# A change to a kernel

A Trainium2 kernel in raw Bass. Each change is traced through the code before it is run; then its result is given, and at the end why.

## The kernel

This version passes the check below. Parts that the changes do not touch are left out, as marked.

~~~python
from contextlib import ExitStack
import concourse.bass as bass
from concourse import mybir
F32 = mybir.dt.float32
F32R = mybir.dt.float32r
BF16 = mybir.dt.bfloat16
I32 = mybir.dt.int32
ALU = mybir.AluOpType
ACT = mybir.ActivationFunctionType
AX_X = mybir.AxisListType.X
P = 128
B, T, D = 4, 512, 128
NT = B * T // P
TPB = T // P
LN_EPS = 1e-5
PHASES = [0, 1, 2, 3, 4, 5, 6, 7]
class Core:
    def __init__(self, nc, ctx):
# ... lines 19 to 21 left out
        self.xn = self.sb("xn", [P, NT, D])
        self.xnT = self.sb("xnT", [D, B * T])
        self.ident = self.sb("ident", [P, P])
        self.ident16 = self.sb("ident16", [P, P], BF16)
        self.eps = self.sb("eps", [P, 1])
        self.bank = [ctx.enter_context(nc.psum_tensor(f"bank{i}", [P, 512], F32)) for i in range(8)]
    def sb(self, name, shape, dt=F32, ctx=None):
        return (ctx or self.ctx).enter_context(self.nc.sbuf_tensor(name, shape, dt))
    def sem(self, name):
        s = self.nc.alloc_semaphore(name=name)
        self.own.append(s)
        return s
# ... lines 34 to 37 left out
class Link:
    def __init__(self, eng, sem, waited=None):
        self.eng, self.sem, self.n, self.base, self.waited = eng, sem, 0, 0, waited
    def __call__(self, ins):
        ins.then_inc(self.sem, 1)
        self.n += 1
        self.eng.wait_ge(self.sem, self.base + self.n)
        if self.waited is not None:
            self.eng.sem_inc(self.waited, 1)
    def start(self, i, per):
        self.first, self.n, self.base = self.n, 0, self.n + i * per
    def end(self, per, passes):
        assert self.n == per, (self.n, per)
        self.n, self.base = self.first + per * passes, 0
def bcast(ap, *dims):
    return bass.AP(ap.tensor, ap.offset, [ap.ap[0], *dims])
class Norm:
    def __init__(self, k, tag, ctx):
# ... lines 56 to 64 left out
        self.turned = k.sem(f"{tag}_turned")
        self.xnT_ready = k.sem(f"{tag}_xnT_ready")
    def statistics(self, dve, link, src):
        for j in range(NT):
            last = dve.bn_stats(self.stats[:, j, :], src[:, j, :])
# ... lines 70 to 73 left out
        dve.tensor_scalar(self.vare[:], self.mv[:, :, 1], LN_EPS, None, ALU.add).then_inc(self.var_ready, 1)
# ... lines 75 to 81 left out
    def normalise(self, dve, link):
        k = self.k
        dve.wait_ge(self.std_ready, 1)
        link(dve.reciprocal(self.rstd[:], self.std[:]))
        for j in range(NT):
            dve.tensor_scalar(k.xn[:, j, :], k.x[:, j, :], self.mv[:, j, 0:1], self.rstd[:, j:j + 1],
                              ALU.subtract, ALU.mult).then_inc(self.xn_ready, 1)
    def tensor(self, pe, src=None, ready=None):
        k = self.k
        src = k.xn if src is None else src
        ready = self.xn_ready if ready is None else ready
        for g in range(B):
            pe.wait_ge(ready, 4 * (g + 1))
            for j in range(4):
                last = pe.transpose(k.bank[g][:, j * P:(j + 1) * P], src[:, 4 * g + j, :], k.ident[:])
            last.then_inc(self.turned, 1)
    def scalar_copy(self, act):
        k = self.k
        for g in range(B):
            act.wait_ge(self.turned, g + 1)
            act.activation(k.xnT[:, g * T:(g + 1) * T], k.bank[g][:], ACT.Copy).then_inc(self.xnT_ready, 1)
def layer_attention(k, tag, w_qkv, b_qkv, w_out, b_out, w1_rpe, b1_rpe, w2_rpe, b2_rpe):
# ... lines 104 to 123 stand in the diff
            return k.sb(f"{tag}_{name}", shape, dt, ctx)
        def sem(name):
            return k.sem(f"{tag}_{name}")
        norm = Norm(k, tag, ctx)
        wqkv = sb("wqkv", [D, 3 * D])
        wout = sb("wout", [D, D])
        bqkv = sb("bqkv", [P, 3 * D])
        bout = sb("bout", [P, D])
        w1c = sb("w1c", [HID, 1])
# ... lines 133 to 169 stand in the diff
            sp.dma_start(w1c[:], w1_rpe.rearrange("a h -> h a"), allow_slow_non_contiguous=True).then_inc(loaded_r, 16)
            sp.dma_start(b1c[:], b1_rpe.rearrange("(h a) -> h a", a=1)).then_inc(loaded_r, 16)
            sp.dma_start(w2[:], w2_rpe).then_inc(loaded_r, 16)
            sp.dma_start(b2c[:], b2_rpe.rearrange("(h a) -> h a", a=1)).then_inc(loaded_r, 16)
            sp.dma_start(wqkv[:], w_qkv).then_inc(loaded_w, 16)
            sp.dma_start(bqkv[:], b_qkv.partition_broadcast(P)).then_inc(loaded_w, 16)
            sp.dma_start(wout[:], w_out).then_inc(loaded_w, 16)
# ... lines 177 to 292 stand in the diff
            for t in range(NT):
                dve.wait_ge(qkv_done, t + 1)
                ps = k.bank[4 + t % 4]
                dve.tensor_tensor(v[:, t, :], ps[:, 2 * D:3 * D], bqkv[:, 2 * D:3 * D], ALU.add)
                if t == 0:
# ... lines 298 to 334 stand in the diff
                xb = k.x[:, g * TPB:(g + 1) * TPB, :].rearrange("p j d -> p (j d)")
                dve.tensor_tensor(xb, xb, k.bank[4 + g][:], ALU.add).then_inc(added, 1)
        @block.tensor
        def _(pe):
            pe.wait_ge(act_order, 1)
# ... lines 340 to 407 stand in the diff
                last.then_inc(o_turned, 1)
            for g in range(B):
                pe.wait_ge(oT_ready, g + 1)
                for j in range(TPB):
                    last = pe.matmul(k.bank[4 + g][:, j * D:(j + 1) * D], oT[:, (g * TPB + j) * P:(g * TPB + j + 1) * P], wout[:], start=True, stop=True)
                last.then_inc(projected, 1)
def layer_moe_experts(k, tag, gate_w, w1, w2):
    nc = k.nc
    E, F = w1.shape[0], w1.shape[2]
    CAP = int(2.0 * T / E)
    FT = F // P
    OUT_BANKS = (6, 7, 3, 4)
    R = B * E
    assert CAP == P and CAP % 8 == 0 and E % 2 == 0 and FT == B
    with ExitStack() as ctx:
        def sb(name, shape, dt=F32):
            return k.sb(f"{tag}_{name}", shape, dt, ctx)
        def sem(name):
            return k.sem(f"{tag}_{name}")
# ... lines 427 to 432 left out
        table = sb("table", [P, 1])
# ... lines 434 to 436 left out
        rows = sb("rows", [R, 2, T])
# ... lines 438 to 441 left out
        slot = sb("slot", [R, T])
        slots = sb("slots", [P, E, NT])
# ... lines 444 to 446 left out
        left = sb("left", [P, NT, D])
        pick = sb("pick", [P, 2, NT, P], BF16)
        own = sb("own", [P, 2, NT])
        place = sb("place", [P, B, T])
# ... lines 451 to 455 left out
        loaded_w = [sem("loaded_w0"), sem("loaded_w1")]
        order, pool_order, number_made = sem("order"), sem("pool_order"), sem("number_made")
        gwT_turned, gwT_ready, logits_ready = sem("gwT_turned"), sem("gwT_ready"), sem("logits_ready")
        shifted, exped, probs_ready = sem("shifted"), sem("exped"), sem("probs_ready")
# ... lines 460 to 463 left out
        turned, place_ready, gate_ready = sem("pturned"), sem("place_ready"), sem("gate_ready")
# ... lines 465 to 467 left out
        def _(sp):
            sp.dma_start(gw[:], gate_w).then_inc(loaded_gw, 16)
            sp.sem_inc(w_used, 2)
            with sp.Fori(0, E // 2) as i:
                for s in range(2):
                    sp.wait_ge(w_used, i * 2 + s + 1)
                    sp.dma_start(w1s[:, s, :], w1[bass.ds(i * 2 + s, 1), :, :].rearrange("e d f -> d (e f)")).then_inc(loaded_w[s], 16)
                    sp.dma_start(w2s[:, s, :, :], w2[bass.ds(i * 2 + s, 1), :, :].rearrange("e (t p) d -> p (e t) d", p=P))\
                        .then_inc(loaded_w[s], 16)
        @block.gpsimd
        def _(pool):
            k.clear_past()
            pool.iota(number[:], [[1, P]], base=0, channel_multiplier=0, allow_small_or_imprecise_dtypes=True).then_inc(number_made, 1)
            pool.memset(ones[:], 1.0).then_inc(number_made, 1)
            pool.wait_ge(number_made, 2)
            pool.sem_inc(pick_used, 2)
            for i in range(2):
                pool.wait_ge(part_made, i + 1)
                pool.tensor_tensor(left[:], k.xn[:] if i == 0 else left[:], xpart[:, i, :, :], ALU.subtract).then_inc(part_taken, 1)
            pool.wait_ge(slots_ready, 1)
            with pool.Fori(0, E // 2) as i:
                for s in range(2):
                    pool.wait_ge(pick_used, i * 2 + s + 1)
                    pool.tensor_copy(own[:, s, :], slots[:, bass.ds(i * 2 + s, 1), :].rearrange("p e j -> p (e j)")).then_inc(own_ready, 1)
                    pool.wait_ge(own_ready, i * 2 + s + 1)
                    pool.sem_inc(own_seen, 1)
# ... lines 494 to 498 left out
        def _(act):
# ... lines 500 to 502 left out
            act.activation(xpart[:, 0, :, :], k.xn[:], ACT.Copy).then_inc(part_made, 1)
            act.wait_ge(shifted, 1)
            act.activation(probs[:], probs[:], ACT.Exp).then_inc(exped, 1)
            for i in range(2):
                act.wait_ge(part_taken, i + 1)
                act.activation(xpart[:, i + 1, :, :], left[:], ACT.Copy).then_inc(part_made, 1)
            act.activation(table[:], k.eps[:], ACT.Gelu)
            with act.Fori(0, E // 2) as i:
                for s in range(2):
# ... lines 512 to 514 left out
                    act.activation(xin[:], k.bank[0][:], ACT.Copy).then_inc(xin_copied, 1)
# ... lines 516 to 521 left out
        def _(dve):
            link = Link(dve, order)
            dve.sem_inc(gelu_done, 2)
            dve.sem_inc(out_added, B)
            dve.sem_inc(h_ready, 1)
            dve.sem_inc(y_done, 1)
            dve.sem_inc(y_ready, 1)
            dve.sem_inc(place_ready, 2)
# ... lines 530 to 535 left out
            dve.tensor_tensor(probs[:], logits, bcast(lmax[:, 0:1], (1, NT), (0, E)), ALU.subtract).then_inc(shifted, 1)
            dve.wait_ge(exped, 1)
            link(dve.tensor_reduce(psum_e[:], probs[:], AX_X, ALU.add))
            link(dve.reciprocal(prec[:], psum_e[:]))
            link(dve.tensor_tensor(probs[:], probs[:], bcast(prec[:, 0:1], (1, NT), (0, E)), ALU.mult))
# ... lines 541 to 543 left out
            link(dve.tensor_copy(rows[:, 0, :], k.bank[6][0:R, :]))
            for r in range(CAP // 8):
                link(dve.max(best[:], rows[:, r % 2, :]))
# ... lines 547 to 574 left out
        def _(pe):
# ... lines 576 to 604 left out
            def turn(e, s, n):
# ... lines 606 to 653 left out
def layer_linear_attention(k, tag, Wq, Wk, Wv, Wo, bo, gamma, beta):
    nc = k.nc
    with ExitStack() as ctx:
        def sb(name, shape, dt=F32):
            return k.sb(f"{tag}_{name}", shape, dt, ctx)
        def sem(name):
            return k.sem(f"{tag}_{name}")
# ... lines 661 to 683 left out
        loaded_w = sem("loaded_w")
        order, pool_order = sem("order"), sem("pool_order")
# ... lines 686 to 806 left out
def layer_scan(k, tag, w_in, conv_w, conv_b, w_xproj, w_dt, b_dt, A_log, Dskip, w_out, ln_g, ln_b):
    nc = k.nc
    DI, N = A_log.shape
# ... lines 810 to 814 left out
    with ExitStack() as ctx:
        def sb(name, shape, dt=F32):
            return k.sb(f"{tag}_{name}", shape, dt, ctx)
        def sem(name):
            return k.sem(f"{tag}_{name}")
# ... lines 820 to 846 left out
        loaded_w = sem("loaded_w")
        order, pool_order, act_order, waited = sem("order"), sem("pool_order"), sem("act_order"), sem("waited")
# ... lines 849 to 870 left out
        def _(pool):
# ... lines 872 to 875 left out
            for part in range(3):
                link(pool.affine_select(out=spread[:], in_=spread[:], compare_op=ALU.not_equal, fill=1.0, base=-2 * N * part,
                                        pattern=[[-1, 2 * N], [0, P]], channel_multiplier=1))
# ... lines 879 to 1079 left out
def layer_moe_tokens(k, tag, gate_weight, gate_bias, w_gate, w_up, w_down, s_gate, s_up, s_down, a_gate, a_up, a_down):
    nc = k.nc
    E, I = w_gate.shape[0], w_gate.shape[2]
    L, AI = a_gate.shape[0], a_gate.shape[2]
    SI = s_gate.shape[1]
    NG, TOPK, SCALE, ALPHA = 4, 6, 0.2, 0.1
# ... lines 1086 to 1092 left out
    STK = 3 * E + L
    with ExitStack() as ctx:
        def sb(name, shape, dt=F32):
            return k.sb(f"{tag}_{name}", shape, dt, ctx)
        def sem(name):
            return k.sem(f"{tag}_{name}")
# ... lines 1099 to 1111 left out
        score = sb("score", [P, NT, E])
# ... lines 1113 to 1133 left out
        rest = sb("rest", [P, NT, E])
        stack = sb("stack", [P, NT, STK], BF16)
# ... lines 1136 to 1142 left out
        loaded_gw, loaded_early, loaded_in, loaded_w = sem("loaded_gw"), sem("loaded_early"), sem("loaded_in"), sem("loaded_w")
        x_high_ready, x_low_ready, high_ready, low_ready = sem("x_high_ready"), sem("x_low_ready"), sem("high_ready"), sem("low_ready")
        early_done, early_kept, early_spread = sem("early_done"), sem("early_kept"), sem("early_spread")
        order, spread_made = sem("order"), sem("spread_made")
# ... lines 1147 to 1167 left out
        def _(pool):
# ... lines 1169 to 1174 left out
            for part in range(3):
                v = spread[:, 0:ET * P].rearrange("r (e i) -> r e i", i=I)
                link(pool.affine_select(out=v, in_=v, compare_op=ALU.not_equal, fill=1.0, base=-E * part,
                                        pattern=[[-1, E], [0, I]], channel_multiplier=1))
            v = spread[:, ET * P:].rearrange("r (e i) -> r e i", i=AI)
            link(pool.affine_select(out=v, in_=v, compare_op=ALU.not_equal, fill=1.0, base=-3 * E,
                                    pattern=[[-1, L], [0, AI]], channel_multiplier=1))
# ... lines 1182 to 1370 left out
def layer_delta(k, tag, Wq, Wk, Wv, Wb, conv_q, conv_k, conv_v, g, Wo):
    nc = k.nc
    H = Wb.shape[1]
    HD = D // H
    TAPS = conv_q.shape[2]
    CH = 64
    NCH = T // CH
    LEVELS = CH.bit_length() - 1
    with ExitStack() as ctx:
        def sb(name, shape, dt=F32):
            return k.sb(f"{tag}_{name}", shape, dt, ctx)
        def sem(name):
            return k.sem(f"{tag}_{name}")
# ... lines 1384 to 1413 left out
        qk = sb("qk", [P, B, NCH, B])
# ... lines 1415 to 1419 left out
        loaded_w = sem("loaded_w")
        order, pool_order = sem("order"), sem("pool_order")
# ... lines 1422 to 1427 left out
        cT_ready, x_done, x_ready, y_done, yT_done, m_ready, mT_ready = (sem("cT_ready"), sem("x_done"), sem("x_ready"), sem("y_done"),
                                                                          sem("yT_done"), sem("m_ready"), sem("mT_ready"))
        t_ready, wu_done, w_copied, u_copied = sem("t_ready"), sem("wu_done"), sem("w_copied"), sem("u_copied")
        qk_ready, qk_done, o_ready, osq_ready, on_done, oroot_ready, on_ready, out_done = (
# ... lines 1432 to 1447 left out
        def _(pool):
# ... lines 1449 to 1469 left out
            link(pool.affine_select(out=early[:], in_=early[:], compare_op=ALU.is_ge, fill=0.0, base=0,
                                    pattern=[[1, B], [0, NCH], [-1, B]], channel_multiplier=0))
# ... lines 1472 to 1482 left out
        def _(act):
# ... lines 1484 to 1507 left out
            for n in range(2 * B):
                act.wait_ge(n_turned, n + 1)
                dst = (kbn, vbn)[n // B]
# ... lines 1511 to 1526 left out
        def _(dve):
# ... lines 1528 to 1591 left out
            def first(ap):
# ... lines 1593 to 1602 left out
            for b in range(B):
                ov = o[:, b, :].rearrange("p (n c) -> p n c", c=CH)
# ... lines 1605 to 1792 left out
~~~

## The check

Each version is built for the chip and then run in the instruction-level simulator with its race detector on. The run must end, and the outputs must be finite and agree with the reference within bounds. A version can fail by a data race, a semaphore race, a deadlock, NaN or inf, wrong values, a read of memory that it has not written, or a refusal by the build. The simulator fills memory that was never written with NaN and refuses most reads of bytes that still belong to an earlier tile.

## Change 1, to the kernel above

~~~diff
--- before.py
+++ after.py
@@ -104,20 +104,19 @@
     nc = k.nc
     HID, H = w2_rpe.shape
     HD = D // H
-    HP = H // 2
     PARTS = 8
+    LIVE = 6 * HD
     SCALE = float(HD) ** -0.5
     SPAN = 2 * T
     WIDE = 2 * T - P
-    U = H * TPB
     GH = 4
     NG = H // GH
+    GROUPS = NG * B
     VW = 32
-    NN, NR, NV = 4, 4, 12
-    TURN, COPY = 2, 3
-    MIX = COPY + TPB
-    GROUP = GH * TPB
-    LEAVE, BACK, SCALE_O = MIX + GROUP, MIX + GROUP + 1, MIX + GROUP + 3
+    STEPS = 8
+    LAG = 11
+    LAST = GROUPS * STEPS
+    RING1, RING2, NPT, NSLOT = 3, 3, 8, 3
     PRODUCTS = [(0, 0), (0, 1), (1, 0), (1, 1), (0, 2), (2, 0)]
     with ExitStack() as ctx:
         def sb(name, shape, dt=F32):
@@ -133,37 +132,62 @@
         b1c = sb("b1c", [HID, 1])
         w2 = sb("w2", [HID, H])
         b2c = sb("b2c", [H, 1])
-        rel = sb("rel", [HID, SPAN])
-        mag = sb("mag", [HID, SPAN])
+        turn = sb("turn", [P, P])
+        ident_r = sb("ident_r", [P, P], F32R)
+        scratch = nc.dram_tensor(f"{tag}_scratch", [H, SPAN], F32)
+        scratch_high = nc.dram_tensor(f"{tag}_scratch_high", [H, SPAN], F32)
+        scratch_low = nc.dram_tensor(f"{tag}_scratch_low", [H, SPAN], F32)
+        table = sb("table", [P, 2, NT * 2 * D])
+        bias = table[:, :, 0:GH * WIDE].rearrange("p s (h w) -> p s h w", w=WIDE)
+        qk = table[:, 1, :].rearrange("p (t s d) -> p t s d", s=2, d=D)
+        bias_high = sb("bias_high", [P, 2, GH, WIDE], F32R)
+        bias_low = sb("bias_low", [P, 2, GH, WIDE], F32R)
+        curve_high = bias_high[0:H, 1, :, :].rearrange("p h w -> p (h w)")[:, 0:SPAN]
+        curve_low = bias_low[0:H, 1, :, :].rearrange("p h w -> p (h w)")[:, 0:SPAN]
+        v = k.xn
+        v1 = sb("v1", [P, 2, TPB, GH, VW])
+        rest = sb("rest", [P, 2, TPB, D])
+        part = sb("part", [P, 2, 3, NT, D], BF16)
+        stack = sb("stack", [P, NSLOT, 2, TPB, GH, PARTS, HD], BF16)
+        qkT = sb("qkT", [P, NSLOT, 2, 2, T], BF16)
+        qmT = sb("qmT", [P, 2, 2, T], BF16)
+        neg = sb("neg", [P, 2, T])
+        nmax = sb("nmax", [P, 2, 2, TPB, 2])
+        mrest = sb("mrest", [P, TPB, 2])
+        probT = sb("probT", [P, NPT, T])
+        rel = probT[0:HID, 0:2, :].rearrange("p a t -> p (a t)")
+        mag = probT[0:HID, 2:4, :].rearrange("p a t -> p (a t)")
         curve = rel[0:H]
-        bias = sb("bias", [P, H, WIDE])
-        scratch = nc.dram_tensor(f"{tag}_scratch", [H, SPAN], F32)
-        qk = sb("qk", [P, NT, 2, D])
-        v = k.xn
-        v1 = sb("v1", [P, TPB, H, VW])
-        rest = sb("rest", [P, 2, TPB, D])
-        part = sb("part", [P, 2, 3, TPB, D], BF16)
-        stack = sb("stack", [P, 2, TPB, H, PARTS, HD], BF16)
-        qkT = sb("qkT", [P, HP, 2, T], BF16)
-        neg = sb("neg", [P, NN, T])
-        nmax = sb("nmax", [P, NN, 1])
-        prob = sb("prob", [P, NR, T])
-        side = prob[0:HID, 0:2, :].rearrange("p a t -> p (a t)")
-        probT = sb("probT", [P, NV, T])
-        mixT = sb("mixT", [P, 2, GH, P])
-        rsum = sb("rsum", [P, GH, TPB])
+        xnR = probT[:, 4:8, :].rearrange("p a t -> p (a t)")
+        mixT = sb("mixT", [P, 2, T])
+        side = mixT[0:HID, :, :].rearrange("p a t -> p (a t)")
+        rsum = sb("rsum", [P, TPB, GH])
         o, oT = k.xn, k.xnT
-        loaded_w, loaded_r, loaded_bias = sem("loaded_w"), sem("loaded_r"), sem("loaded_bias")
-        waited, order, pool_order, act_order = sem("waited"), sem("order"), sem("pool_order"), sem("act_order")
-        rel_ready, curve_turned, curve_ready, curve_stored = sem("rel_ready"), sem("curve_turned"), sem("curve_ready"), sem("curve_stored")
+        loaded_w, loaded_r = sem("loaded_w"), sem("loaded_r")
+        loaded_bias, loaded_parts = [sem("loaded_bias0"), sem("loaded_bias1")], [sem("loaded_parts0"), sem("loaded_parts1")]
+        order, pool_order, act_order = sem("order"), sem("pool_order"), sem("act_order")
+        rel_ready, curve_turned, curve_ready, curve_split, curve_stored = (
+            sem("rel_ready"), sem("curve_turned"), sem("curve_ready"), sem("curve_split"), sem("curve_stored"))
+        turn_ready, ident_ready, reversed_done, xnR_ready = sem("turn_ready"), sem("ident_ready"), sem("reversed"), sem("xnR_ready")
         side_ready, logd = sem("side_ready"), sem("logd")
-        qkv_done, qkv_ready = sem("qkv_done"), sem("qkv_ready")
-        parts_made = sem("parts_made")
-        stacked, parts_turned, parts_ready = sem("stacked"), sem("parts_turned"), sem("parts_ready")
-        scored, biased, exped, prob_turned = sem("scored"), sem("biased"), sem("exped"), sem("prob_turned")
-        probT_ready = [sem("probT_by_act"), sem("probT_by_dve")]
-        mixed, mixT_ready, mix_back, o_ready, v1_ready = sem("mixed"), sem("mixT_ready"), sem("mix_back"), sem("o_ready"), sem("v1_ready")
+        qkv_done, qkv_ready, parts_made = sem("qkv_done"), sem("qkv_ready"), sem("parts_made")
+        stacked, v1_ready, turned, copied, m_ready = sem("stacked"), sem("v1_ready"), sem("parts_turned"), sem("copied"), sem("m_ready")
+        scored, biased, scored_back, exped = sem("scored"), sem("biased"), sem("scored_back"), sem("exped")
+        mixed, mixT_ready, mix_back, o_ready = sem("mixed"), sem("mixT_ready"), sem("mix_back"), sem("o_ready")
         o_turned, oT_ready, projected, added, x_ready = sem("o_turned"), sem("oT_ready"), sem("projected"), sem("added"), sem("x_ready")
+        FIRST, END = -STEPS, (GROUPS - 1) * STEPS + 2 * LAG + 1
+        turn_at = {}
+        for step in range(FIRST, END):
+            n, r = step // STEPS, step % STEPS
+            what = {1: (n - 1, 1, True), 3: (n + 1, 0, False), 5: (n, 0, True), 7: (n + 1, 1, False)}.get(r)
+            if what and 0 <= what[0] < GROUPS:
+                turn_at[step] = what
+        turn_place = {what: place for place, what in enumerate(turn_at.values())}
+        def turns_before(step):
+            return sum(at < step for at in turn_at)
+        def group_at(step, lag):
+            n, r = (step - lag) // STEPS, (step - lag) % STEPS
+            return n if r == 0 and 0 <= n < GROUPS else None
         block = ctx.enter_context(nc.Block())
         @block.sync
         def _(sp):
@@ -177,116 +201,134 @@
             sp.dma_start(bout[:], b_out.partition_broadcast(P)).then_inc(loaded_w, 16)
             sp.wait_ge(curve_ready, 2)
             sp.dma_start(scratch[:, :], curve).then_inc(curve_stored, 16)
-            sp.wait_ge(curve_stored, 16)
-            for h in range(0, H, 4):
-                src = bass.AP(scratch, h * SPAN, [[1, P], [SPAN, 4], [1, WIDE]])
-                sp.dma_start(bias[:, h:h + 4, :], src).then_inc(loaded_bias, 16)
-                sp.wait_ge(loaded_bias, 4 * h + 16)
+            sp.wait_ge(curve_split, 2)
+            sp.dma_start(scratch_high[:, :], curve_high.bitcast(F32)).then_inc(curve_stored, 16)
+            sp.dma_start(scratch_low[:, :], curve_low.bitcast(F32)).then_inc(curve_stored, 16)
+            sp.wait_ge(curve_stored, 48)
+            for g in range(NG):
+                if g == 1:
+                    sp.wait_ge(parts_made, 2 + B - 1)
+                if g >= 2:
+                    sp.wait_ge(biased, (g - 1) * B * 2 * STEPS)
+                src = [bass.AP(d, g * GH * SPAN, [[1, P], [SPAN, GH], [1, WIDE]]) for d in (scratch, scratch_high, scratch_low)]
+                sp.dma_start(bias[:, g % 2, :, :], src[0]).then_inc(loaded_bias[g % 2], 16)
+                if g >= 2:
+                    sp.wait_ge(scored_back, (g - 1) * B * 2 * STEPS)
+                sp.dma_start(bias_high[:, g % 2, :, :].bitcast(F32), src[1]).then_inc(loaded_parts[g % 2], 16)
+                sp.dma_start(bias_low[:, g % 2, :, :].bitcast(F32), src[2]).then_inc(loaded_parts[g % 2], 16)
         @block.gpsimd
         def _(pool):
             k.clear_past()
-            link = Link(pool, pool_order, waited)
-            pool.iota(rel[:], [[1, SPAN]], base=1 - T, channel_multiplier=0, allow_small_or_imprecise_dtypes=True).then_inc(rel_ready, 1)
+            link = Link(pool, pool_order)
+            pool.iota(rel, [[1, SPAN]], base=1 - T, channel_multiplier=0, allow_small_or_imprecise_dtypes=True).then_inc(rel_ready, 1)
+            link(pool.memset(turn[:], 0.0))
+            pool.affine_select(out=turn[:], in_=turn[:], compare_op=ALU.not_equal, fill=1.0, base=1 - P, pattern=[[1, P]], channel_multiplier=1)\
+                .then_inc(turn_ready, 1)
             link(pool.memset(stack[:], 0.0))
+            for slot in range(NSLOT):
+                link(pool.memset(stack[:, slot, 1, :, :, PARTS - 2:PARTS, 0], 1.0))
             link(pool.memset(v1[:], 0.0))
-            link(pool.memset(v1[:, :, :, HD:HD + 1], 1.0))
+            for slot in range(2):
+                link(pool.memset(v1[:, slot, :, :, HD:HD + 1], 1.0))
             pool.wait_ge(loaded_w, 64)
             pool.wait_ge(norm.xn_ready, NT)
             pool.tensor_tensor(k.x[:], k.x[:], bcast(bout[:, 0:1], (0, NT), (1, D)), ALU.add).then_inc(x_ready, 1)
-            pool.wait_ge(qkv_ready, NT)
-            pool.tensor_copy(v1[:, :, :, 0:HD], v[:, 0:TPB, :].rearrange("p j (h d) -> p j h d", d=HD)).then_inc(v1_ready, 1)
-            pool.wait_ge(stacked, 2)
-            with pool.Fori(0, B - 1) as b:
-                link.start(b, 2 * (2 * 3) + 1)
+            def split(b):
+                tiles = slice(b * TPB, (b + 1) * TPB)
+                pool.wait_ge(qkv_ready, (b + 1) * TPB)
                 for s in range(2):
                     whole, left = rest[:, 0, :, :], rest[:, 1, :, :]
-                    link(pool.tensor_copy(whole, qk[:, bass.ds(b * TPB + TPB, TPB), s, :]))
+                    link(pool.tensor_copy(whole, qk[:, tiles, s, :]))
                     for i in range(3):
-                        link(pool.tensor_copy(part[:, s, i, :, :], whole if i == 0 else left))
+                        last = pool.tensor_copy(part[:, s, i, tiles, :], whole if i == 0 else left)
+                        link(last)
                         if i < 2:
-                            link(pool.tensor_tensor(left, whole if i == 0 else left, part[:, s, i, :, :], ALU.subtract))
-                pool.wait_ge(parts_turned, b * HP + HP)
-                pool.sem_inc(waited, 1)
+                            link(pool.tensor_tensor(left, whole if i == 0 else left, part[:, s, i, tiles, :], ALU.subtract))
+                pool.sem_inc(parts_made, 1)
+            pool.wait_ge(parts_made, 2)
+            for n in range(GROUPS):
+                g, b = n // B, n % B
+                tiles, columns = slice(b * TPB, (b + 1) * TPB), slice(g * GH * HD, (g + 1) * GH * HD)
+                if 0 < n < B:
+                    split(n)
+                if n >= NSLOT:
+                    pool.wait_ge(turned, turn_place[n - NSLOT, 1, True] + 1)
                 for s in range(2):
                     for r, pair in enumerate(PRODUCTS):
-                        last = pool.tensor_copy(stack[:, s, :, :, r, :], part[:, s, pair[s], :, :].rearrange("p j (h d) -> p j h d", d=HD))
-                    last.then_inc(stacked, 1)
-                pool.wait_ge(mixed, b * H + H + NV // TPB)
-                pool.sem_inc(waited, 1)
-                link(pool.tensor_copy(v1[:, :, :, 0:HD], v[:, bass.ds(b * TPB + TPB, TPB), :].rearrange("p j (h d) -> p j h d", d=HD)))
-                pool.sem_inc(v1_ready, 1)
-                link.end(2 * (2 * 3) + 1, B - 1)
+                        last = pool.tensor_copy(stack[:, n % NSLOT, s, :, :, r, :], part[:, s, pair[s], tiles, columns].rearrange("p j (h d) -> p j h d", d=HD))
+                last.then_inc(stacked, 1)
+                pool.wait_ge(qkv_ready, (b + 1) * TPB)
+                if n >= 2:
+                    pool.wait_ge(mixed, (n - 1) * TPB)
+                pool.tensor_copy(v1[:, n % 2, :, :, 0:HD], v[:, tiles, columns].rearrange("p j (h d) -> p j h d", d=HD)).then_inc(v1_ready, 1)
         @block.scalar
         def _(act):
             link = Link(act, act_order)
             norm.scalar_sqrt(act)
+            act.activation(ident_r[:], k.ident[:], ACT.Copy).then_inc(ident_ready, 1)
             act.wait_ge(side_ready, 1)
-            act.activation(mag[:], mag[:], ACT.Ln, bias=1.0).then_inc(logd, 1)
+            act.activation(mag, mag, ACT.Ln, bias=1.0).then_inc(logd, 1)
             act.wait_ge(side_ready, 2)
             act.wait_ge(loaded_r, 64)
-            link(act.activation(mag[:], mag[:], ACT.Relu, bias=b1c[:, 0:1], scale=w1c[:, 0:1]))
+            link(act.activation(mag, mag, ACT.Relu, bias=b1c[:, 0:1], scale=w1c[:, 0:1]))
             norm.scalar_copy(act)
             for i in range(2):
                 act.wait_ge(curve_turned, i + 1)
                 act.activation(curve[:, i * T:(i + 1) * T], k.bank[4 + i][0:H, :], ACT.Identity, bias=b2c[:, 0:1]).then_inc(curve_ready, 1)
-            act.wait_ge(pool_order, 1)
-            for s in range(2):
-                act.wait_ge(parts_made, s + 1)
-                for r, pair in enumerate(PRODUCTS):
-                    last = act.activation(stack[:, s, :, :, r, :], part[:, s, pair[s], :, :].rearrange("p j (h d) -> p j h d", d=HD), ACT.Copy)
-                last.then_inc(stacked, 1)
-            with act.Fori(0, B) as b:
-                def copy_parts(hp):
-                    act.wait_ge(parts_turned, b * HP + hp + 1)
-                    if hp == 0:
-                        act.wait_ge(scored, b * U + 1)
-                    act.activation(qkT[:, hp, :, :].rearrange("p s t -> p (s t)"), k.bank[6][:].bitcast(BF16), ACT.Copy).then_inc(parts_ready, 1)
-                copy_parts(0)
-                for step in range(U - GROUP + LEAVE + 1):
-                    if step % TPB == 2 and step // TPB + 1 < HP:
-                        copy_parts(step // TPB + 1)
-                    u = step - COPY
-                    if 0 <= u < U and u % 2 == 0:
-                        act.wait_ge(prob_turned, b * U + u + 1 + NR)
-                        act.wait_ge(mixed, b * H + u // TPB + 1)
-                        act.activation(probT[:, u % NV, :], k.bank[2 + u % 2][:], ACT.Copy).then_inc(probT_ready[0], 1)
-                    if step < U:
-                        u = step
-                        act.wait_ge(biased, b * U + u + 3)
-                        act.wait_ge(prob_turned, b * U + u + 1)
-                        act.activation(prob[:, u % NR, :], neg[:, u % NN, :], ACT.Exp, bias=nmax[:, u % NN, :], scale=-1.0).then_inc(exped, 1)
-                    g = (step - LEAVE) // GROUP
-                    if step >= LEAVE and (step - LEAVE) % GROUP == 0:
-                        act.wait_ge(mixed, b * H + (g + 1) * GH + NV // TPB)
-                        act.wait_ge(mix_back, b * NG + g + 1)
-                        act.activation(mixT[:, g % 2, :, :].rearrange("p h t -> p (h t)"), k.bank[4 + g % 2][:], ACT.Copy).then_inc(mixT_ready, 1)
+            act.wait_ge(curve_ready, 2)
+            act.activation(curve_high, curve, ACT.Copy).then_inc(curve_split, 1)
+            def copy_turn(step):
+                n, hp, maxima = turn_at[step]
+                act.wait_ge(turned, turn_place[turn_at[step]] + 1)
+                bank = k.bank[7][:].bitcast(BF16)
+                if maxima:
+                    act.activation(qmT[:, n % 2, hp, :], bank[:, 0:T], ACT.Copy).then_inc(copied, 1)
+                else:
+                    act.activation(qkT[:, n % NSLOT, hp, :, :].rearrange("p s t -> p (s t)"), bank, ACT.Copy).then_inc(copied, 1)
+            def exp(u):
+                act.wait_ge(scored_back, u + 1)
+                if u >= NPT:
+                    act.wait_ge(mixed, (u - NPT) // GH + 1)
+                act.activation(probT[:, u % NPT, :], k.bank[3 + u % RING2][:], ACT.Exp).then_inc(exped, 1)
+            for step in range(FIRST, END):
+                if step in turn_at:
+                    copy_turn(step)
+                if 0 <= step - LAG < LAST:
+                    exp(2 * (step - LAG))
+                    exp(2 * (step - LAG) + 1)
+                n = group_at(step, 2 * LAG - 1)
+                if n is not None:
+                    act.wait_ge(mixed, (n + 1) * TPB)
+                    if n >= 2:
+                        act.wait_ge(mix_back, n - 1)
+                    act.activation(mixT[:, n % 2, :], k.bank[6][:], ACT.Copy).then_inc(mixT_ready, 1)
             for g in range(B):
                 act.wait_ge(o_turned, g + 1)
                 act.activation(oT[:, g * T:(g + 1) * T], k.bank[g][:], ACT.Copy).then_inc(oT_ready, 1)
         @block.vector
         def _(dve):
             link = Link(dve, order)
-            for s, n in ((biased, 2), (exped, NN), (prob_turned, NR), (mixed, NV // TPB), (probT_ready[0], 1), (probT_ready[1], 1),
-                         (mixT_ready, 2), (mix_back, 2), (o_ready, 1), (parts_ready, 1), (scored, 1)):
-                dve.sem_inc(s, n)
             norm.statistics(dve, link, k.x)
             dve.wait_ge(rel_ready, 1)
-            dve.scalar_tensor_tensor(mag[:], rel[:], -1.0, rel[:], ALU.mult, ALU.max).then_inc(side_ready, 1)
-            link(dve.tensor_scalar(side, rel[:], 0.0, 2.0, ALU.is_ge, ALU.mult))
+            dve.scalar_tensor_tensor(mag, rel, -1.0, rel, ALU.mult, ALU.max).then_inc(side_ready, 1)
+            link(dve.tensor_scalar(side, rel, 0.0, 2.0, ALU.is_ge, ALU.mult))
             link(dve.tensor_scalar(side, side, -1.0, None, ALU.add))
             dve.wait_ge(logd, 1)
-            dve.tensor_tensor(mag[:], mag[:], side, ALU.mult).then_inc(side_ready, 1)
+            dve.tensor_tensor(mag, mag, side, ALU.mult).then_inc(side_ready, 1)
             norm.normalise(dve, link)
+            for g in range(B):
+                dve.wait_ge(reversed_done, g + 1)
+                dve.tensor_copy(xnR[:, g * T:(g + 1) * T], k.bank[4 + g][:]).then_inc(xnR_ready, 1)
             def split_first_batch():
                 dve.wait_ge(qkv_ready, TPB)
                 for s in range(2):
                     left = rest[:, s, :, :]
                     for i in range(3):
                         src = qk[:, 0:TPB, s, :] if i == 0 else left
-                        last = dve.tensor_copy(part[:, s, i, :, :], src)
+                        last = dve.tensor_copy(part[:, s, i, 0:TPB, :], src)
                         if i < 2:
                             link(last)
-                            link(dve.tensor_tensor(left, src, part[:, s, i, :, :], ALU.subtract))
+                            link(dve.tensor_tensor(left, src, part[:, s, i, 0:TPB, :], ALU.subtract))
                     last.then_inc(parts_made, 1)
             dve.wait_ge(loaded_w, 64)
             dve.wait_ge(norm.turned, B)
@@ -298,37 +340,50 @@
                     link(dve.tensor_scalar(bqkv[:, 0:D], bqkv[:, 0:D], SCALE, None, ALU.mult))
                 dve.scalar_tensor_tensor(qk[:, t, 0, :], ps[:, 0:D], SCALE, bqkv[:, 0:D], ALU.mult, ALU.add)
                 dve.tensor_tensor(qk[:, t, 1, :], ps[:, D:2 * D], bqkv[:, D:2 * D], ALU.add).then_inc(qkv_ready, 1)
+                if t == 0:
+                    dve.wait_ge(curve_split, 1)
+                    dve.tensor_tensor(curve_low, curve, curve_high.bitcast(F32), ALU.subtract).then_inc(curve_split, 1)
                 if t == TPB - 1:
                     split_first_batch()
-            with dve.Fori(0, B) as b:
-                link.start(b, NG)
-                for step in range(U - GROUP + SCALE_O + 1):
-                    u = step - COPY
-                    if 0 <= u < U and u % 2 == 1:
-                        dve.wait_ge(prob_turned, b * U + u + 1 + NR)
-                        dve.wait_ge(mixed, b * H + u // TPB + 1)
-                        dve.tensor_copy(probT[:, u % NV, :], k.bank[2 + u % 2][:]).then_inc(probT_ready[1], 1)
-                    if step < U:
-                        u = step
-                        h, j = u // TPB, u % TPB
-                        if j == 0 and h % 4 == 0:
-                            dve.wait_ge(loaded_bias, 4 * h + 16)
-                        dve.wait_ge(scored, b * U + u + 2)
-                        dve.wait_ge(exped, b * U + u + 1)
-                        dve.sem_inc(waited, 1)
-                        key0 = bias[:, h, T - 1 + j * P:T + j * P]
-                        keys_back = bcast(key0, (-1, T))
-                        dve.tensor_tensor_reduce(out=neg[:, u % NN, :], in0=k.bank[u % 2][:], in1=keys_back,
-                                                 scale=-1.0, scalar=3e38, op0=ALU.add, op1=ALU.min, accum_out=nmax[:, u % NN, :]).then_inc(biased, 1)
-                    if step >= SCALE_O and (step - SCALE_O) % GROUP == 0:
-                        g = (step - SCALE_O) // GROUP
-                        dve.wait_ge(mix_back, b * NG + g + 3)
-                        dve.sem_inc(waited, 1)
-                        ov = k.bank[7][:].rearrange("p (h j d) -> p h j d", j=TPB, d=VW)
-                        link(dve.reciprocal(rsum[:], ov[:, :, :, HD]))
-                        dst = o[:, bass.ds(b * TPB, TPB), g * GH * HD:(g + 1) * GH * HD].rearrange("p j (h d) -> p h j d", d=HD)
-                        dve.tensor_tensor(dst, ov[:, :, :, 0:HD], rsum[:].unsqueeze(3).to_broadcast([P, GH, TPB, HD]), ALU.mult).then_inc(o_ready, 1)
-                link.end(NG, B)
+            def reduce_max(u):
+                n, r, e = u // (2 * STEPS), u // 2 % STEPS, u % 2
+                hp, j = r // TPB, r % TPB
+                dve.wait_ge(scored, u + 1)
+                if u >= 2:
+                    dve.wait_ge(biased, u - 1)
+                first = bcast(bias[:, n // B % 2, 2 * hp + e, T - P + j * P:T - P + j * P + 1], (-P, TPB), (1, P))
+                dve.tensor_tensor_reduce(out=neg[:, u % 2, :].rearrange("p (c i) -> p c i", i=P), in0=k.bank[u % RING1][:].rearrange("p (c i) -> p c i", i=P),
+                                         in1=first, scale=-1.0, scalar=3e38, op0=ALU.add, op1=ALU.min,
+                                         accum_out=nmax[:, n % 2, hp, j, e:e + 1]).then_inc(biased, 1)
+            def lay_maxima(n, hp):
+                dve.wait_ge(biased, (2 * n + hp + 1) * STEPS)
+                if n or hp:
+                    dve.wait_ge(m_ready, 2 * n + hp)
+                src, slots = nmax[:, n % 2, hp, :, :], stack[:, n % NSLOT, 0, :, 2 * hp:2 * hp + 2, :, 0]
+                link(dve.tensor_copy(slots[:, :, :, PARTS - 2], src))
+                link(dve.tensor_tensor(mrest[:], src, slots[:, :, :, PARTS - 2], ALU.subtract))
+                dve.tensor_copy(slots[:, :, :, PARTS - 1], mrest[:]).then_inc(m_ready, 1)
+            for step in range(END):
+                n, r = step // STEPS, step % STEPS
+                if step < LAST:
+                    if r == 0 and n % B == 0:
+                        dve.wait_ge(loaded_bias[n // B % 2], 16 * (n // B // 2 + 1))
+                    if r == 0 and n >= 2:
+                        dve.wait_ge(m_ready, 2 * (n - 1))
+                    reduce_max(2 * step)
+                    reduce_max(2 * step + 1)
+                    if r % TPB == TPB - 1:
+                        lay_maxima(n, r // TPB)
+                n = group_at(step, 2 * LAG)
+                if n is not None:
+                    g, b = n // B, n % B
+                    dve.wait_ge(mix_back, n + 1)
+                    if n:
+                        dve.wait_ge(o_ready, n)
+                    ov = k.bank[7][:].rearrange("p (j h d) -> p j h d", h=GH, d=VW)
+                    link(dve.reciprocal(rsum[:], ov[:, :, :, HD]))
+                    dst = o[:, b * TPB:(b + 1) * TPB, g * GH * HD:(g + 1) * GH * HD].rearrange("p j (h d) -> p j h d", d=HD)
+                    dve.tensor_tensor(dst, ov[:, :, :, 0:HD], rsum[:].unsqueeze(3).to_broadcast([P, TPB, GH, HD]), ALU.mult).then_inc(o_ready, 1)
             dve.wait_ge(x_ready, 1)
             for g in range(B):
                 dve.wait_ge(projected, g + 1)
@@ -340,68 +395,99 @@
             for i in range(2):
                 pe.matmul(k.bank[4 + i][0:H, :], w2[:], mag[:, i * T:(i + 1) * T], start=True, stop=True).then_inc(curve_turned, 1)
             norm.tensor(pe)
+            pe.wait_ge(curve_ready, 2)
+            pe.wait_ge(turn_ready, 1)
+            for g in range(B):
+                for j in range(TPB):
+                    last = pe.matmul(k.bank[4 + g][:, j * P:(j + 1) * P], k.xn[:, g * TPB + j, :], turn[:], start=True, stop=True)
+                last.then_inc(reversed_done, 1)
             pe.wait_ge(loaded_w, 64)
-            pe.wait_ge(curve_ready, 2)
             for t in range(NT):
                 pe.wait_ge(norm.xnT_ready, t // TPB + 1)
+                pe.wait_ge(xnR_ready, max(t // TPB, min(t, 3)) + 1)
                 if t >= 4:
                     pe.wait_ge(qkv_ready, t - 3)
-                pe.matmul(k.bank[4 + t % 4][:, 0:3 * D], k.xnT[:, t * P:(t + 1) * P], wqkv[:], start=True, stop=True).then_inc(qkv_done, 1)
+                pe.matmul(k.bank[4 + t % 4][:, 0:D], k.xnT[:, t * P:(t + 1) * P], wqkv[:, 0:D], start=True, stop=True)
+                pe.matmul(k.bank[4 + t % 4][:, D:3 * D], xnR[:, t * P:(t + 1) * P], wqkv[:, D:3 * D], start=True, stop=True).then_inc(qkv_done, 1)
             pe.wait_ge(qkv_ready, NT)
-            with pe.Fori(0, B) as b:
-                def turn_parts(hp):
-                    pe.wait_ge(parts_ready, b * HP + hp + 1)
-                    bank = k.bank[6][:].bitcast(BF16)
-                    for s in range(2):
-                        for j in range(TPB):
-                            last = pe.transpose(bank[:, s * T + j * P:s * T + (j + 1) * P],
-                                                stack[:, s, j, 2 * hp:2 * hp + 2, :, :].rearrange("p h r d -> p (h r d)"), k.ident16[:])
-                    last.then_inc(parts_turned, 1)
-                pe.wait_ge(stacked, b * 2 + 2)
-                turn_parts(0)
-                for step in range(U - GROUP + BACK + 1):
-                    if step % TPB == 1 and step // TPB + 1 < HP:
-                        turn_parts(step // TPB + 1)
-                    if step < U:
-                        u = step
-                        h, j = u // TPB, u % TPB
-                        if j == 0:
-                            pe.wait_ge(parts_ready, b * HP + h // 2 + 2)
-                        pe.wait_ge(biased, b * U + u + 1)
-                        r = slice(64 * (h % 2), 64 * (h % 2) + 64)
-                        pe.matmul(k.bank[u % 2][:], qkT[r, h // 2, 0, j * P:(j + 1) * P], qkT[r, h // 2, 1, :], start=True, stop=True).then_inc(scored, 1)
-                    u = step - MIX
-                    if 0 <= u < U:
-                        h, c = u // TPB, u % TPB
-                        g = h // GH
-                        if c == 0:
-                            if h == 0:
-                                pe.wait_ge(v1_ready, b + 1)
-                            if h % GH == 0:
-                                pe.wait_ge(mixT_ready, b * NG + g + 1)
-                            for ready in probT_ready:
-                                pe.wait_ge(ready, b * (U // 2) + 2 * h + 3)
-                        for j in range(TPB):
-                            last = pe.matmul(k.bank[4 + g % 2][VW * j:VW * (j + 1), (h % GH) * P:(h % GH + 1) * P], v1[:, c, h, :],
-                                             probT[:, (h * TPB + j) % NV, c * P:(c + 1) * P], start=(c == 0), stop=(c == TPB - 1),
-                                             tile_position=(0, VW * j))
-                        if c == TPB - 1:
-                            last.then_inc(mixed, 1)
-                    u = step - TURN
-                    if 0 <= u < U:
-                        pe.wait_ge(exped, b * U + u + 1 + NN)
-                        pe.wait_ge(probT_ready[u % 2], b * (U // 2) + u // 2 + 1)
-                        for c in range(TPB):
-                            last = pe.transpose(k.bank[2 + u % 2][:, c * P:(c + 1) * P], prob[:, u % NR, c * P:(c + 1) * P], k.ident[:])
-                        last.then_inc(prob_turned, 1)
-                    if step >= BACK and (step - BACK) % GROUP == 0:
-                        g = (step - BACK) // GROUP
-                        pe.wait_ge(mixT_ready, b * NG + g + 3)
-                        pe.wait_ge(o_ready, b * NG + g + 1)
-                        for i in range(GH):
-                            last = pe.transpose(k.bank[7][:, i * P:(i + 1) * P], mixT[:, g % 2, i, :], k.ident[:])
-                        last.then_inc(mix_back, 1)
-            pe.wait_ge(o_ready, NG * B + 1)
+            pe.wait_ge(ident_ready, 1)
+            def turn_parts(step):
+                n, hp, maxima = turn_at[step]
+                place = turn_place[turn_at[step]]
+                if maxima:
+                    pe.wait_ge(m_ready, 2 * n + hp + 1)
+                else:
+                    pe.wait_ge(stacked, n + 1)
+                if place:
+                    pe.wait_ge(copied, place)
+                backs = sum(group_at(at, 2 * LAG) is not None for at in range(step))
+                if backs:
+                    pe.wait_ge(o_ready, backs)
+                bank = k.bank[7][:].bitcast(BF16)
+                for s in range(1 if maxima else 2):
+                    for j in range(TPB):
+                        last = pe.transpose(bank[:, s * T + j * P:s * T + (j + 1) * P],
+                                            stack[:, n % NSLOT, s, j, 2 * hp:2 * hp + 2, :, :].rearrange("p h r d -> p (h r d)"), k.ident16[:])
+                last.then_inc(turned, 1)
+            def score(step):
+                n, r = step // STEPS, step % STEPS
+                hp, j = r // TPB, r % TPB
+                if j == 0:
+                    pe.wait_ge(copied, turn_place[n, hp, False] + 1)
+                for e in range(2):
+                    u, rows = 2 * step + e, slice(64 * e, 64 * e + LIVE)
+                    if u >= RING1:
+                        pe.wait_ge(biased, u - RING1 + 1)
+                    pe.matmul(k.bank[u % RING1][:], qkT[rows, n % NSLOT, hp, 0, j * P:(j + 1) * P], qkT[rows, n % NSLOT, hp, 1, :],
+                              start=True, stop=True).then_inc(scored, 1)
+            def score_back(at):
+                n, r = at // STEPS, at % STEPS
+                c, hp = r // 2, r % 2
+                if r < 2:
+                    pe.wait_ge(copied, turn_place[n, hp, True] + 1)
+                if r == 0 and n % B == 0:
+                    pe.wait_ge(loaded_parts[n // B % 2], 32 * (n // B // 2 + 1))
+                for e in range(2):
+                    u, rows = 2 * at + e, slice(64 * e, 64 * (e + 1))
+                    if u >= RING2:
+                        pe.wait_ge(exped, u - RING2 + 1)
+                    pe.matmul(k.bank[3 + u % RING2][:], qkT[rows, n % NSLOT, hp, 1, c * P:(c + 1) * P], qmT[rows, n % 2, hp, :], start=True, stop=False)
+                for e in range(2):
+                    u, w0 = 2 * at + e, T - P - c * P
+                    pe.matmul(k.bank[3 + u % RING2][:], ident_r[:], bias_high[:, n // B % 2, 2 * hp + e, w0:w0 + T], start=False, stop=False)
+                    pe.matmul(k.bank[3 + u % RING2][:], ident_r[:], bias_low[:, n // B % 2, 2 * hp + e, w0:w0 + T], start=False, stop=True)\
+                        .then_inc(scored_back, 1)
+            def mix(n, c):
+                pe.wait_ge(exped, n * 2 * STEPS + GH * (c + 1))
+                if c == 0:
+                    pe.wait_ge(v1_ready, n + 1)
+                    if n:
+                        pe.wait_ge(mixT_ready, n)
+                for h in range(GH):
+                    last = pe.matmul(k.bank[6][VW * h:VW * (h + 1), :], v1[:, n % 2, c, h, :], probT[:, (n * 2 * STEPS + GH * c + h) % NPT, :],
+                                     start=(c == 0), stop=(c == TPB - 1), tile_position=(0, VW * h))
+                last.then_inc(mixed, 1)
+            for step in range(FIRST, END):
+                if 0 <= step < LAST:
+                    score(step)
+                if step in turn_at:
+                    turn_parts(step)
+                if 0 <= step - LAG < LAST:
+                    score_back(step - LAG)
+                for c in range(TPB):
+                    n = group_at(step, LAG + 3 + 2 * c)
+                    if n is not None:
+                        mix(n, c)
+                n = group_at(step, 2 * LAG)
+                if n is not None:
+                    pe.wait_ge(mixT_ready, n + 1)
+                    pe.wait_ge(copied, turns_before(step))
+                    if n:
+                        pe.wait_ge(o_ready, n)
+                    for j in range(TPB):
+                        last = pe.transpose(k.bank[7][:, j * P:(j + 1) * P], mixT[:, n % 2, j * P:(j + 1) * P], k.ident[:])
+                    last.then_inc(mix_back, 1)
+            pe.wait_ge(o_ready, GROUPS)
             for g in range(B):
                 for j in range(TPB):
                     last = pe.transpose(k.bank[g][:, j * P:(j + 1) * P], o[:, g * TPB + j, :], k.ident[:])
~~~

### Trace

1. The diff by hunk.
 - Constants: `LIVE = 6 * HD`, `GROUPS = NG * B`, `STEPS = 8`, `LAG = 11`, rings of 3, 3, 8 and 3.
 - Buffers: `table` (views `bias`, `qk`), `bias_high`/`bias_low`, three-slot `stack` and `qkT`, `qmT`, `probT` aliased by `rel`, `mag`, `xnR`, and `mixT` aliased by `side`. New semaphores and `turn_at`.
 - SP: three scratch stores, then per-g loads of bias, high and low.
 - Pool: `turn`, memsets, `split(b)`, and a 16-trip loop that writes `stack` and `v1`.
 - Act: `ident_r`, `curve_high`, `copy_turn`, `exp`, mixT copies.
 - DVE: xnR copies, `curve_low`, `reduce_max`, `lay_maxima`, normalising into `o`.
 - PE: reversal matmuls, split qkv matmuls, and a step loop of score, turn, score_back, mix, back (banks 0-2, 7, 3-5, 6, 7).

2. Numbers. `stack[..., 2 * hp:2 * hp + 2, :, :]` gives 2*8*HD transposed rows, and the 64-row halves need HD = 8. So H = 16, NG = 4, GROUPS = 16, LAST = 128, FIRST = -8, END = 15*8 + 23 = 143.

3. Space, per partition in bytes. table 32768, high and low 57344, v1 and rest 8192, part 24576, stack and qkT 24576, qmT and neg 8192, nmax and mrest 160, probT 16384, mixT 4096, rsum 64, turn and ident_r 1024, weights 4172: 181548. Adding x (taken as 8192), xn, xnT and the identities with eps reaches 206896. Norm's small tiles add about 700, giving about 207600. The Trainium skill puts usable SBUF near 208 KiB = 212992. The printed total fits; lines 19 to 21 are left out.

4. Aliases in `table`. `qk` covers slot 1. Does the g = 1 bias load land on live q and k? `sp.wait_ge(parts_made, 2 + B - 1)` is 5: two from DVE and one from each of the splits for b = 1, 2, 3, each after linked reads. That closes it. For g = 2, `sp.wait_ge(biased, 64)` covers all 64 reductions of head group 0.

5. Aliases in `probT`. Could `exp(0)` overwrite `curve` while it is stored? `score_back(0)` waits `loaded_parts[0]` >= 32, which SP issues only after `curve_stored` 48. Slots 4-7 hold `xnR`; its last readers are PE matmuls awaited through `qkv_done` and `qkv_ready` NT.

6. Reversal. `turn` is 1 where p + i + 1 - 128 = 0, so i = 127 - p. PE waits `turn_ready` and `curve_ready` 2 before banks 4-7. The qkv wait `max(t // TPB, min(t, 3)) + 1` is 1, 2, 3, 4 for t = 0..3, so each bank is copied out before reuse. Writes of `v` into xn follow `qkv_done`, which follows every reversal read.

7. Bias algebra. With key m = cP + 127 - i', the index q - m + T - 1 minus the partition p gives T - P + jP - cP + i'. `first` starts at T - P + jP with steps (-P, 1): equal. In `score_back`, `w0 = T - P - c * P`, and the largest end is 384 + 512 = 896 = WIDE. In bounds.

8. New matmul operands: `ident_r` and the bias parts are both F32R. The DMAs go through `.bitcast(F32)`, so no cast is asked of SP. Bank reuse by opposite row halves (u and u+3) is separated by `biased` and `exped` waits, as the skill's PSUM page requires for different row tiles.

9. Maxima. For n = 0, hp = 0, u runs 0..7, and `lay_maxima` waits `biased` 8. The (0, 0, True) turn at step 5 waits `m_ready` 1, laid at DVE step 3. The last turn, (15, 1, True), falls at step 129, inside END. Consistent.

10. turn_at by hand: -5 (0,0,F), -1 (0,1,F), 3 (1,0,F), 5 (0,0,T), 7 (1,1,F), 9 (0,1,T), 11 (2,0,F), 13 (1,0,T), 15 (2,1,F), 17 (1,1,T), 19 (3,0,F). In general the first turn of group n sits at PE step 8n - 5.

11. Mix times. `group_at(step, LAG + 3 + 2 * c)` has lags 14, 16, 18, 20. So mix(0,0..3) stand at PE steps 14, 16, 18, 20, each adding 1 to `mixed`; `mixed` reaches 4 only at step 20. The removed DVE line `dve.sem_inc(s, n)` had pre-raised `mixed`, and nothing printed does so now.

12. Pool's loop. Can it supply `stacked` in time?
 - n = 0: stacked 1, then v1 with no `mixed` wait.
 - n = 1: split(1), stacked 2, v1 slot 1.
 - n = 2: split(2), stacked 3, then `pool.wait_ge(mixed, (n - 1) * TPB)` = `mixed` >= 4 before rewriting v1 slot 0.
 - n = 3: split(3), `turned` wait on place of (0,1,True) at step 9, then stacked 4.
 The `then_inc(stacked, 1)` stands outside the `for s` loop, so it adds one per group. Stacked 4 therefore cannot come before `mixed` is 4, because Pool's waits are taken in program order.

13. PE at step 19. `turn_at[19]` is (3, 0, False), so `turn_parts` runs `pe.wait_ge(stacked, n + 1)` = stacked >= 4. PE has then issued mixes only at steps 14, 16 and 18, so `mixed` is 3. The fourth, mix(0,3), is at step 20, behind this wait on the same instruction stream. PE waits for Pool's fourth stack; Pool waits for PE's fourth mix.

14. Could another stream break the cycle? `stacked` is incremented only by Pool, and `mixed` only by `last.then_inc(mixed, 1)` in `mix`. The skill's reordering on TensorE pulls LDWEIGHTS ahead of matmuls; it does not move matmuls past each other, and a wait in the stream stays before the later mix. The cycle is independent of timing.

15. Act and DVE up to there. Act at step 15 runs exp(8), needing `mixed` 1, met at step 14. exp(16) at step 19 needs (16 - 8)//4 + 1 = 3, met at step 18. So nothing stalls earlier, and step 19 is reached.

16. Remaining places. Bank 7 sharing is guarded both ways by `copied` and `o_ready`, and bank 6 by `mixT_ready`. g = 1 bias loads await split(3), which also sits behind Pool's stuck wait, but are needed only at step 32.

17. Weighing. Layout, aliases and algebra held; the step schedule does not. The PE/Pool cycle at step 19 is certain on every schedule and precedes any output. The forecast is a deadlock: PE held at `stacked` >= 4 and Pool at `mixed` >= 4.

Verdict before the run: it deadlocks (chance of passing: 3 in 100).

### Result

The version deadlocked.

~~~text
DeadlockException: Deadlock detected!
simulate(): machine quiescent with 18 timeline(s) still parked — deadlock:
  core 0 I-101: parked on SemWait { wait: SyncWait { sync_type: semaphore, id: 129, ant_name: Some("la_parts_made"), wait_mode: sem_ge_imm, wait_value: Some(5), wait_reg: None }, receive_overhead_ns: 0 }
  core 0 I-1754: parked on SemWait { wait: SyncWait { sync_type: semaphore, id: 135, ant_name: Some("la_scored"), wait_mode: sem_ge_imm, wait_value: Some(41), wait_reg: None }, receive_overhead_ns: 11 }
  core 0 I-236: parked on SemWait { wait: SyncWait { sync_type: semaphore, id: 139, ant_name: Some("la_mixed"), wait_mode: sem_ge_imm, wait_value: Some(4), wait_reg: None }, receive_overhead_ns: 35 }
[cut]
~~~

## Trying a fix

Steps 12 and 13 found it: I-236 is Pool's `mixed` >= 4 and I-1754 is DVE's `scored` >= 41, after PE's step-19 scores; I-101 is SP's `parts_made` >= 5. The message is cut before PE. `stack` for n + 1 must precede `v1` for n.

~~~diff
--- before.py
+++ after.py
@@ -246,4 +246,11 @@
                             link(pool.tensor_tensor(left, whole if i == 0 else left, part[:, s, i, tiles, :], ALU.subtract))
                 pool.sem_inc(parts_made, 1)
+            def fill_v1(n):
+                g, b = n // B, n % B
+                tiles, columns = slice(b * TPB, (b + 1) * TPB), slice(g * GH * HD, (g + 1) * GH * HD)
+                pool.wait_ge(qkv_ready, (b + 1) * TPB)
+                if n >= 2:
+                    pool.wait_ge(mixed, (n - 1) * TPB)
+                pool.tensor_copy(v1[:, n % 2, :, :, 0:HD], v[:, tiles, columns].rearrange("p j (h d) -> p j h d", d=HD)).then_inc(v1_ready, 1)
             pool.wait_ge(parts_made, 2)
             for n in range(GROUPS):
@@ -258,8 +265,7 @@
                         last = pool.tensor_copy(stack[:, n % NSLOT, s, :, :, r, :], part[:, s, pair[s], tiles, columns].rearrange("p j (h d) -> p j h d", d=HD))
                 last.then_inc(stacked, 1)
-                pool.wait_ge(qkv_ready, (b + 1) * TPB)
-                if n >= 2:
-                    pool.wait_ge(mixed, (n - 1) * TPB)
-                pool.tensor_copy(v1[:, n % 2, :, :, 0:HD], v[:, tiles, columns].rearrange("p j (h d) -> p j h d", d=HD)).then_inc(v1_ready, 1)
+                if n:
+                    fill_v1(n - 1)
+            fill_v1(GROUPS - 1)
         @block.scalar
         def _(act):
~~~

`v1` for n waits for the mix at PE step 8n + 4 and is needed at 8n + 14. The `stack` write ahead of it, for n + 1, waits for a turn at 8n - 7 and is needed at 8n + 3; the next is needed at 8n + 11. Every wait points back. Both rings keep their guards, `v1_ready` still reaches 16, and no space is added. The risk is a race or wrong values in the back transposes, never reached before. Chance of passing: 85 in 100.

The patched version passed the check.

The pass confirms the cure: the in-order cycle is gone, and the later groups, back transposes and output agree with the reference (the patched version was not run on a chip). Every wait stays, so it silences nothing. It adds one order: `v1` for group n now also follows `stack` for n + 1, with its split or `turned` wait. A third `v1` slot, with the wait begun at n = 3 and lowered to `(n - 2) * TPB`, could serve instead, untested.

## Why change 1 failed

The rule comes from the code: each stream takes its waits in program order, so a wait ahead of an increment must be met by an event that does not itself need that increment. No timing opens a closed cycle, so a chip would hang too (not run).

Before the change, PE took the next batch's `stacked` wait only after every mix of the current batch, and Pool wrote that `stack` ahead of its `mixed` wait.

The trace in hindsight. Step 13 decided it, on the order fixed by steps 10 to 12, which hold. Step 16's remark that the g = 1 loads sit behind Pool's stuck wait showed in the message as well. Step 3 rested partly on left-out lines: the size of x, "taken as 8192", and Norm's "about 700"; the build settles that the buffers fit, not the exact total. The first run stopped before the later groups could test what steps 4 and 7 to 9 say of them. The patched version ran them all and passed, so the check found no second fault there.

To carry over. When hand-scheduled engine streams run with different lags, write each wait's and its increment's step as a formula in the group number. Check that no unrelated wait placed earlier in a helper engine's stream, here slot reuse of `v1` ahead of the next `stacked`, needs a step later than the one it holds up.
